# A change to a kernel

A Trainium2 kernel in raw Bass. Each change is traced through the code before it is run; then its result is given, and at the end why.

## The inputs

From the reference program:

~~~python
kernel_name = 'mk_xattn_ffn_d2_seqx_r4_804a04'
~~~

The reference program's inputs, by name, type and shape:

~~~text
x: float32 [4, 512, 256]
ctx_1024: float32 [4, 512, 256]
mask_Bx16xSxS2_ff0: float32 [4, 16, 512, 512]
L0_xattn_W_q: float32 [256, 512]
L0_xattn_W_k: float32 [256, 512]
L0_xattn_W_v: float32 [256, 256]
L0_xattn_W_o: float32 [256, 256]
L0_xattn_lambda_q1: float32 [16, 16]
L0_xattn_lambda_k1: float32 [16, 16]
L0_xattn_lambda_q2: float32 [16, 16]
L0_xattn_lambda_k2: float32 [16, 16]
L0_xattn_rms_scale: float32 [16]
L0_ffn_router_W: float32 [256, 8]
L0_ffn_router_b: float32 [8]
L0_ffn_W1: float32 [8, 256, 1024]
L0_ffn_b1: float32 [8, 1024]
L0_ffn_W2: float32 [8, 1024, 256]
L0_ffn_b2: float32 [8, 256]
L1_xattn_ln_l_w: float32 [256]
L1_xattn_ln_l_b: float32 [256]
L1_xattn_ln_c_w: float32 [256]
L1_xattn_ln_c_b: float32 [256]
L1_xattn_Wq: float32 [256, 1024]
L1_xattn_Wkv: float32 [256, 2048]
L1_xattn_Wo: float32 [1024, 256]
L1_xattn_bo: float32 [256]
L1_ffn_w1: float32 [1024, 256]
L1_ffn_conv_w: float32 [1024, 1, 3]
L1_ffn_conv_b: float32 [1024]
L1_ffn_w2: float32 [256, 1024]
~~~

## The kernel

This version passes the check below. Parts that the changes do not touch are left out, as marked.

~~~python
from contextlib import ExitStack
import numpy as np
import concourse.bass as bass
from concourse import mybir
F32 = mybir.dt.float32
BF16 = mybir.dt.bfloat16
I32 = mybir.dt.int32
ALU = mybir.AluOpType
ACT = mybir.ActivationFunctionType
AX = mybir.AxisListType
P = 128
BATCH, SEQ, DIM = 4, 512, 256
TOK_TILES = SEQ // P
ALL_TILES = BATCH * TOK_TILES
DK = DIM // P
# ... lines 16 to 42 left out
    def done(self, instruction):
        instruction.then_inc(self.sem, 1)
        self.n += 1
        return self.n
    def wait(self, n=None):
        n = self.n if n is None else n
        at = self.base + n
        self.eng.wait_ge(self.sem, at if self.turn is None else self.turn * self.per_turn + at)
def flat(ap):
    return ap.rearrange("p a n -> p (a n)")
def diff_attention(nc, ctx_outer, T, A):
    with ExitStack() as ctx:
        def sb(name, shape, dt=F32):
            return ctx.enter_context(nc.sbuf_tensor("a_" + name, shape, dt))
        def sem(name):
            return ctx_outer.enter_context(nc.semaphore("a_" + name))
        psum = [ctx.enter_context(nc.psum_tensor(f"a_bank{i}", [P, 512], F32)) for i in range(8)]
        score_ps, turn_ps, value_ps, job_ps = psum[0:4], psum[4:6], psum[6], psum[7]
        x_res, ident = T["x_res"], T["ident"]
        HALF = TOK_TILES // 2
        SCALE = 1.0 / float(np.sqrt(DH))
        PARTS = 3
        wq = sb("wq", [P, DK, FEATS])
        wk = sb("wk", [P, DK, FEATS])
        wv = sb("wv", [P, DK, DIM])
        wo = sb("wo", [P, DK, DIM])
# ... lines 69 to 84 left out
        oT = sb("oT", [P, DK, SEQ])
# ... lines 86 to 94 left out
        moments = sb("moments", [P, ALL_TILES, 2])
# ... lines 96 to 105 left out
        S = {n: sem(n) for n in names}
# ... lines 107 to 124 left out
        def planned(u, first, last, delay=0):
# ... lines 126 to 147 left out
        with nc.Block() as block:
# ... lines 149 to 322 left out
            def _(act):
# ... lines 324 to 338 left out
                def root(batches):
                    act.activation(rstd[:, 0, batches], moments[:, batches, 1], ACT.Sqrt, bias=T["eps"][:, :]).then_inc(S["act_setup"], 1)
# ... lines 341 to 383 left out
            def _(dve):
# ... lines 385 to 411 left out
                def split(i, c, bank=job_ps):
                    dve.wait_ge(S["part1"], c * 8 + i + 1)
                    if not (isinstance(c, int) and c == 0 and i < 1):
                        dve.wait_ge(S["part3"], c * 8 + i)
                    dve.scalar_tensor_tensor(out=rest[:, :], in0=bank[:, :], scalar=SCALE if i % 2 else 1.0,
                                             in1=part[:, i % 2, 0, :], op0=ALU.mult, op1=ALU.subtract).then_inc(S["rest_ready"], 1)
# ... lines 418 to 485 left out
                def add_out(i, c):
                    dve.wait_ge(S["wo_mm"], c * 2 + i + 1)
                    xq = flat(xv[:, one(c), i * 2 * DIM:(i + 1) * 2 * DIM])
# ... lines 489 to 551 left out
def layernorm_all(dve, own, sem_stats, sem_std, std_at, x_res, stats, moments, rstd, out, sem_batch=None):
# ... lines 553 to 567 left out
def experts(nc, ctx_outer, T, A):
    with ExitStack() as ctx:
        def sb(name, shape, dt=F32):
            return ctx.enter_context(nc.sbuf_tensor("b_" + name, shape, dt))
        def sem(name):
            return ctx_outer.enter_context(nc.semaphore("b_" + name))
        psum = [ctx.enter_context(nc.psum_tensor(f"b_bank{i}", [P, 512], F32)) for i in range(8)]
        x_res, ident = T["x_res"], T["ident"]
        stats = sb("stats", [P, ALL_TILES, 6])
        moments = sb("moments", [P, ALL_TILES, 2])
# ... lines 578 to 588 left out
        before = sb("before", [P, P], BF16)
# ... lines 590 to 620 left out
        S = {n: sem(n) for n in names}
        EB, NTILE = EXPERTS, ALL_TILES
        with nc.Block() as block:
# ... lines 624 to 669 left out
            def _(pe):
# ... lines 671 to 704 left out
                with pe.Fori(0, SLOT_TILES // 2) as i:
# ... lines 706 to 713 left out
                    def down(r):
                        pe.wait_ge(S["relu_act"], 2 * i + r + 1)
                        pe.wait_ge(S["relu_dve"], 2 * i + r + 1)
                        pe.wait_ge(S["all_w2_in"], 16 * EXPERTS)
                        for f in range(FF_TILES):
                            mm = pe.matmul(psum[6 + r][:, 0:DIM], hiddenT[:, r, f, :], flat(w2_all[:, bass.ds(experts_now[r] * FF_TILES + f, 1), :]),
                                           start=f == 0, stop=f == FF_TILES - 1)
                        mm.then_inc(S["y_mm"], 1)
# ... lines 722 to 762 left out
            def _(dve):
# ... lines 764 to 789 left out
                at, step = 0, 1
                while step < NTILE:
                    dve.tensor_copy(cum[:, 1 - at, 0:step, :], cum[:, at, 0:step, :])
                    do(dve.tensor_tensor(cum[:, 1 - at, step:, :], cum[:, at, step:, :], cum[:, at, 0:NTILE - step, :], ALU.add))
                    at, step = 1 - at, 2 * step
# ... lines 795 to 798 left out
                here, step = 1, 1
                while step < EB:
                    dve.tensor_copy(need[:, 3 - here, 0:step], need[:, here, 0:step])
                    do(dve.tensor_tensor(need[:, 3 - here, step:], need[:, here, step:], need[:, here, 0:EB - step], ALU.add))
                    here, step = 3 - here, 2 * step
# ... lines 804 to 855 left out
HD = 64
INNER = HEADS * HD
PAIRS = HEADS // 2
CLIP = 11.0
HID = 1024
HID_TILES = HID // P
ROUND = 1.5 * 2.0 ** 23
QMAX = 127.0
HALF_PAIRS = PAIRS // 2
def cross_attention_and_ffn(nc, ctx_outer, T, A, out):
    with ExitStack() as ctx:
        def sb(name, shape, dt=F32):
            return ctx.enter_context(nc.sbuf_tensor("c_" + name, shape, dt))
        def sem(name):
            return ctx_outer.enter_context(nc.semaphore("c_" + name))
        score_ps = ctx.enter_context(nc.psum_tensor("c_scores", [P, 4, 512], F32))
        value_ps = ctx.enter_context(nc.psum_tensor("c_values", [P, 2, 512], F32))
        sum_ps = ctx.enter_context(nc.psum_tensor("c_sums", [P, 512], F32))
        bank = ctx.enter_context(nc.psum_tensor("d_bank", [P, 512], F32))
        x_res, ident = T["x_res"], T["ident"]
        SCALE = HD ** -0.5
        QUARTER = SEQ // TOK_TILES
        wq = sb("wq", [P, DK, INNER])
        wkv = sb("wkv", [P, DK, 2 * INNER])
        wo = sb("wo", [P, PAIRS, DIM])
        bo = sb("bo", [P, DIM])
        ln_col = sb("ln_col", [P, 4, DK])
        stats = sb("stats", [P, ALL_TILES, 6])
        moments, rstd = T["moments"], T["rstd"]
        now = sb("now", [P, 2, 12])
        rows = sb("rows", [P, TOK_TILES, DIM])
        rowsT = sb("rowsT", [P, DK, SEQ])
        qT = sb("qT", [P, PAIRS, SEQ])
        oT = qT
# ... lines 890 to 893 left out
        key_sum = sb("key_sum", [P, 2, 2, SEQ])
# ... lines 895 to 898 left out
        w1T = sb("w1T", [P, DK, HID], BF16)
        w2T = sb("w2T", [P, HID_TILES, DIM], BF16)
        ones = sb("ones", [P, P])
        taps = sb("taps", [P, 4, HID_TILES])
# ... lines 903 to 907 left out
        d_rstd = sb("d_rstd", [P, 2, TOK_TILES])
        tok = sb("tok", [P, 4, TOK_TILES])
        tok2 = sb("tok2", [P, 4, TOK_TILES])
# ... lines 911 to 922 stand in the diff
            return act_h[:, f // 2, :].bitcast(BF16)[:, (f % 2) * SEQ:(f % 2 + 1) * SEQ]
# ... lines 924 to 934 stand in the diff
        ACT_JOBS, DVE_JOBS, N_JOBS = copied("a", len(JOBS)), copied("d", len(JOBS)), len(JOBS)
        EARLY = range(len(EARLY_JOBS))
        LATE = range(len(EARLY_JOBS), N_JOBS)
        STEPS = PAIRS * TOK_TILES
# ... lines 939 to 950 stand in the diff
            return bass.ds(b, 1)
        def over_batches(eng, body):
# ... lines 953 to 956 left out
        with nc.Block() as block:
# ... lines 958 to 996 left out
                sp.wait_ge(T["stored"], 16 * BATCH)
            @block.gpsimd
# ... lines 999 to 1006 stand in the diff
                s.then_inc(S["ones_ready"], 1)
                for t in range(ALL_TILES):
# ... lines 1009 to 1024 stand in the diff
                    pool.tensor_tensor(xb, xb, bo[:, :].rearrange("p (a n) -> p a n", a=1).broadcast_to([P, TOK_TILES, DIM]), ALU.add).then_inc(S["bo_added"], 1)
                    for p in range(PAIRS):
                        acc = key_sum[:, p % 2, :, :]
                        for k in range(1, TOK_TILES):
                            if k > 1:
                                own.wait()
                            elif not (first and p < 2):
                                pool.wait_ge(S["sums"], b * PAIRS + p - 1)
                            pool.wait_ge(S["exp"], b * STEPS + p * TOK_TILES + k + 1)
                            begin = prob[:, p % 2, 0, :, :] if k == 1 else acc
                            s = pool.tensor_tensor(acc, begin, prob[:, p % 2, k, :, :], ALU.add)
# ... lines 1036 to 1049 stand in the diff
                def job(b, first, j):
                    kind, f, _ = JOBS[j]
                    to = score_ps[:, j % 4, :]
                    upto = max(j - 3, {"ctx": 0, "k": 2, "v": 2, "lat": 0, "q": JOB_AT["lat", 1] + 1}[kind])
# ... lines 1054 to 1062 left out
                        pe.wait_ge(S["lat_ready"], b + 1)
                    if kind in ("lat", "ctx"):
                        for q in range(TOK_TILES):
# ... lines 1066 to 1072 stand in the diff
                    else:
                        t, half = f // 2, f % 2
                        for k in range(DK):
# ... lines 1076 to 1096 left out
                def key_sums(b, first, g):
                    pe.wait_ge(S["summed"], b * PAIRS + g + 1)
                    if g % HALF_PAIRS == 0 and not (first and g == 0):
                        pe.wait_ge(S["recip_ready"], b * 2 + g // HALF_PAIRS)
                    for m in range(2):
# ... lines 1102 to 1115 stand in the diff
                        pe.transpose(bank[:, j * HID_TILES:(j + 1) * HID_TILES], tap_rows[:, j, :], ident[0:HID_TILES, 0:HID_TILES])
                    pe.wait_ge(S["w_summed"], 4)
                    pe.matmul(bank[:, P:P + 4], ones[:, :], w_sum[:, :], start=True, stop=True).then_inc(S["bank_written"], 1)
                def turn_weight(n):
                    i, a, c = turned_weight(n)
                    pe.wait_ge(S["tern_ready"], 1 if i else 2)
                    pe.wait_ge(S["bank_read"], n + 1)
                    for r in range(4):
                        f = 4 * c + r
# ... lines 1125 to 1147 stand in the diff
                    for q in range(TOK_TILES):
                        mm = pe.transpose(bank[:, q * P:(q + 1) * P], top[:, 0, q * P:(q + 1) * P], ident[:, :])
                    mm.then_inc(S["bank_written"], 1)
                def down(b, half):
                    if half == 0:
                        pe.wait_ge(S["hq_ready"], b * HID_TILES)
                    pe.wait_ge(S["bank_read"], use(b, Y + half))
                    for t in range(2):
                        q = 2 * half + t
                        for f in range(HID_TILES):
                            mm = pe.matmul(bank[:, t * DIM:(t + 1) * DIM], hq(f)[:, q * P:(q + 1) * P], w2T[:, f, :],
                                           start=f == 0, stop=f == HID_TILES - 1)
                    mm.then_inc(S["bank_written"], 1)
# ... lines 1161 to 1165 left out
                def body(b, first, last):
# ... lines 1167 to 1173 left out
                    pe.wait_ge(S["pro_dve"], (b + 1) * DVE_JOBS)
                    for p in range(PAIRS + 1):
                        for k in range(0, TOK_TILES, 2):
# ... lines 1177 to 1183 stand in the diff
                                values(b, first, p - 1, k + 1)
                            if p == HALF_PAIRS + 2 and k == 0:
                                key_sums(b, first, HALF_PAIRS)
                        if p and p != HALF_PAIRS + 1:
                            key_sums(b, first, p - 1)
                    if not last:
                        for j in EARLY:
# ... lines 1191 to 1193 left out
                            if first and j in WEIGHT_AFTER:
                                turn_weight(WEIGHT_AFTER[j])
                            if not first and j == TOP_AFTER:
# ... lines 1197 to 1208 stand in the diff
                for k in range(DK):
                    turn_xq(BATCH, k)
# ... lines 1211 to 1216 stand in the diff
                down(BATCH, 1)
            @block.scalar
            def _(act):
                def root(i, src):
                    act.wait_ge(S["stats_ready"], i + 1)
                    act.activation(rstd[:, i, 0, :], src, ACT.Sqrt, bias=T["eps"][:, :]).then_inc(S["std_ready"], 1)
                act.wait_ge(S["ln_in"], 64 * DK)
                def copy_job(b, j):
                    kind, f, engines = JOBS[j]
                    from_bank = score_ps[:, j % 4, :]
# ... lines 1227 to 1232 stand in the diff
                        s = act.copy(v[:, f // 2, (f % 2) * 512:(f % 2 + 1) * 512], from_bank)
                    s.then_inc(S["pro_act"], 1)
                def evict(b, g):
                    act.wait_ge(S["values"], b * STEPS + (g + 1) * TOK_TILES)
                    act.copy(oT[:, g, :], value_ps[:, g % 2, :]).then_inc(S["evicted"], 1)
                def copy_weight(n):
# ... lines 1239 to 1244 left out
                    s.then_inc(S["bank_read"], 1)
                def token_root(b):
                    act.wait_ge(S["d_stats_ready"], b)
# ... lines 1248 to 1274 stand in the diff
                        act.activation(flat(side[:, :, :]), w_raw[:, i, c * 1024:(c + 1) * 1024], ACT.Abs, accum_out=w_sum[:, 2 * i + c:2 * i + c + 1]
                                       ).then_inc(S["w_summed"], 1)
                        act.wait_ge(S["w_summed"], 2 * i + c + 1)
                def body(b, first, last):
# ... lines 1279 to 1282 left out
                    for p in range(PAIRS):
                        for k in range(TOK_TILES):
                            n = p * TOK_TILES + k
                            act.wait_ge(S["clipped"], b * STEPS + n + 1)
                            tile = prob[:, p % 2, k, :, :]
# ... lines 1288 to 1295 stand in the diff
                    else:
                        for f in range(HID_TILES - 1):
                            silu(b, f)
# ... lines 1299 to 1302 left out
                    for j in [] if last else EARLY:
                        if j == 2 and not first:
                            silu(b, HID_TILES - 1)
# ... lines 1306 to 1325 stand in the diff
                def do(instruction):
                    own.done(instruction)
                    own.wait()
# ... lines 1329 to 1359 left out
                do(dve.tensor_tensor(moments[:, 1, :, 0], moments[:, 0, :, 1], rstd[:, 0, 1, :], ALU.mult))
                dve.tensor_tensor(moments[:, 1, :, 1], moments[:, 1, :, 0], rstd[:, 0, 1, :], ALU.mult).then_inc(S["stats_ready"], 1)
                dve.wait_ge(S["std_ready"], 2)
# ... lines 1363 to 1378 stand in the diff
                        if k == 0:
                            dve.wait_ge(S["summed"], b * PAIRS + p - 1)
                    dve.wait_ge(S["scores"], b * STEPS + p * TOK_TILES + k + 1)
                    dve.tensor_scalar(prob[:, p % 2, k, :, :], score_ps[:, 2 * (k % 2):2 * (k % 2) + 2, :], -CLIP, CLIP, ALU.max, ALU.min
                                      ).then_inc(S["clipped"], 1)
# ... lines 1384 to 1392 left out
                def normalise(b, g):
                    if g % HALF_PAIRS == 0:
                        dve.wait_ge(S["recip_in"], (b * 2 + g // HALF_PAIRS + 1) * 32)
                    dve.wait_ge(S["evicted"], b * PAIRS + g + 1)
                    dve.tensor_tensor(oT[:, g, :], oT[:, g, :], recip_b[:, g % HALF_PAIRS, :], ALU.mult).then_inc(S["normed"], 1)
                def add_out(b):
                    dve.wait_ge(S["bo_added"], b + 1)
                    for h in range(2):
                        dve.wait_ge(S["wo_mm"], 2 * b + h + 1)
                        xq = flat(xv[:, one(b), h * 512:(h + 1) * 512])
                        dve.tensor_tensor(xq, value_ps[:, h, :], xq, ALU.add).then_inc(S["wo_added"], 1)
                def weights_ternary():
# ... lines 1405 to 1408 left out
                    dve.tensor_scalar(taps[:, 0:3, :].rearrange("p j f -> p (j f)"), bank[:, 0:3 * HID_TILES], w_inv[:, 0:1], None, ALU.mult
                                      ).then_inc(S["bank_read"], 1)
                    do(dve.reciprocal(w_scale[:, :], w_inv[:, :]))
                    for i in (1, 0):
                        do(dve.tensor_scalar(w_raw[:, i, :], w_raw[:, i, :], w_scale[:, i:i + 1], ROUND, ALU.mult, ALU.add))
# ... lines 1414 to 1420 stand in the diff
                def tokens_moments(b):
                    for q in range(TOK_TILES):
                        s = dve.bn_aggr(d_moments[:, q, :], d_stats[:, q, :])
                    s.then_inc(S["d_stats_ready"], 1)
                def tokens_normalise(b):
                    dve.wait_ge(S["d_std_ready"], b)
                    do(dve.reciprocal(d_rstd[:, 1, :], d_rstd[:, 0, :]))
                    for q in range(TOK_TILES):
                        s = dve.tensor_scalar(z[:, q, :], flat(xv[:, one(b - 1), q * DIM:(q + 1) * DIM]),
                                              d_moments[:, q, 0:1], d_rstd[:, 1, q:q + 1], ALU.subtract, ALU.mult)
                    do(s)
                    do(dve.tensor_reduce(tok[:, 0, :], z[:, :, :], AX.X, ALU.max, apply_absolute_value=True))
                def tokens_scale(b):
                    do(dve.tensor_scalar(tok[:, 0, :], tok[:, 0, :], 1e-5, None, ALU.max))
                    own.done(dve.tensor_scalar(tok[:, 3, :], tok[:, 0, :], 1.0 / QMAX, None, ALU.mult))
                    do(dve.reciprocal(tok[:, 1, :], tok[:, 0, :]))
                    do(dve.tensor_scalar(tok[:, 2, :], tok[:, 1, :], QMAX, None, ALU.mult))
                def tokens_round(b):
                    for q in range(TOK_TILES):
                        s = dve.tensor_scalar(z[:, q, :], z[:, q, :], tok[:, 2, q:q + 1], ROUND, ALU.mult, ALU.add)
                    do(s)
                    dve.tensor_scalar(z[:, :, :], z[:, :, :], ROUND, None, ALU.subtract).then_inc(S["xq_ready"], 1)
                def spread_out(name, column):
# ... lines 1444 to 1458 stand in the diff
                                               apply_absolute_value=True))
                def top_both(b):
                    own.wait()
                    dve.tensor_tensor(top[:, 0, :], top[:, 0, :], top[:, 1, :], ALU.max).then_inc(S["top_done"], 1)
                def token_scales(b):
                    dve.wait_ge(S["bank_written"], use(b, TOP) + 1)
                    dve.tensor_reduce(tok2[:, 0, :], bank[:, :].rearrange("p (q n) -> p q n", n=P), AX.X, ALU.max).then_inc(S["bank_read"], 1)
                    dve.wait_ge(S["bank_read"], use(b, TOP) + 1)
                    do(dve.tensor_scalar(tok2[:, 0, :], tok2[:, 0, :], 1e-5, None, ALU.max))
                    own.done(dve.tensor_scalar(tok2[:, 3, :], tok2[:, 0, :], w_inv[:, 1:2], 1.0 / QMAX, ALU.mult, ALU.mult))
                    do(dve.reciprocal(tok2[:, 1, :], tok2[:, 0, :]))
# ... lines 1470 to 1569 stand in the diff
        T["x_res"] = ctx.enter_context(nc.sbuf_tensor("x_res", [P, ALL_TILES, DIM], F32))
        T["ident"] = ctx.enter_context(nc.sbuf_tensor("ident", [P, P], F32))
        T["eps"] = ctx.enter_context(nc.sbuf_tensor("eps", [P, 1], F32))
        T["slot"] = ctx.enter_context(nc.sbuf_tensor("slot", [P, ALL_TILES], I32))
        T["gate"] = ctx.enter_context(nc.sbuf_tensor("gate", [P, ALL_TILES], F32))
        T["moments"] = ctx.enter_context(nc.sbuf_tensor("moments", [P, 3, ALL_TILES, 2], F32))
        T["rstd"] = ctx.enter_context(nc.sbuf_tensor("rstd", [P, 3, 2, ALL_TILES], F32))
        T["zeros"] = ctx.enter_context(nc.sbuf_tensor("zeros", [P, DIM], F32))
        T["slots_zeroed"] = ctx.enter_context(nc.semaphore("slots_zeroed"))
        T["x_sorted"] = nc.dram_tensor("x_sorted", (FETCHED_TILES * P, DIM), F32, kind="Internal").ap()
        T["zero_count"] = 16 * FETCHED_TILES
        T["ident_ready"] = ctx.enter_context(nc.semaphore("ident_ready"))
        T["stored"] = ctx.enter_context(nc.semaphore("stored"))
# ... lines 1583 to 1609 left out
~~~

## The check

Each version is built for the chip and then run in the instruction-level simulator with its race detector on. The run must end, and the outputs must be finite and agree with the reference within bounds. A version can fail by a data race, a semaphore race, a deadlock, NaN or inf, wrong values, a read of memory that it has not written, or a refusal by the build. The simulator fills memory that was never written with NaN and refuses most reads of bytes that still belong to an earlier tile.

## Change 1, to the kernel above

~~~diff
--- before.py
+++ after.py
@@ -911,12 +911,12 @@
         spread = sb("spread", [P, TOK_TILES, P])
         undo = sb("undo", [P, SEQ])
         xqT = sb("xqT", [P, DK, SEQ], BF16)
-        h_pad = sb("h_pad", [P, 2, SEQ + 2])
+        latT = sb("latT", [P, DK, SEQ])
         side = sb("side", [P, 2, SEQ])
         act_h = sb("act_h", [P, HID_TILES, SEQ])
         top = sb("top", [P, 2, SEQ])
+        scaled = key_sum[:, 0, :, :]
         z = flat(side[:, :, :]).rearrange("p (q d) -> p q d", d=DIM)
-        up = top[:, 1, :]
         w_raw = flat(act_h[:, :, :]).rearrange("p (i n) -> p i n", i=2)
         tap_rows, tap_raw = spread[0:HID_TILES, :, :], undo[0:HID_TILES, 0:3 * P]
         def hq(f):
@@ -924,11 +924,11 @@
         names = ("w_in wkv_in ln_in bo_in stats_ready std_ready ones_ready ctx_in lat_ready ctx_ready bo_added "
                  "pro_mm pro_act pro_dve scores exp clipped summed values evicted sums recip_ready recip_out recip_in normed wo_mm wo_added dve_own pool_own "
                  "ffn_in taps_in w_summed rows_ready tern_ready bank_written bank_read "
-                 "d_stats_ready d_std_ready xq_ready undo_spread centre side_added conv_done silu top_done up_spread scaled_even hq_ready").split()
+                 "d_stats_ready d_std_ready xq_ready undo_spread wide_scaled centre silu top_done up_spread hq_ready tail_written tail_read").split()
         S = {n: sem(n) for n in names}
         gathered = [sem(f"gathered{g}") for g in range(BATCH)]
-        EARLY_JOBS = [("ctx", 0, "a"), ("ctx", 1, "a")] + [("k", f, "a") for f in range(PAIRS)] + [("v", f, "a") for f in range(8)]
-        JOBS = EARLY_JOBS + [("lat", 0, "d"), ("lat", 1, "d")] + [("q", f, "d") for f in range(PAIRS)]
+        EARLY_JOBS = [("ctx", 0, "a"), ("ctx", 1, "a")] + [("k", f, "a") for f in range(PAIRS)] + [("v", f, "a") for f in range(8)] + [("lat", 0, "a"), ("lat", 1, "a")]
+        JOBS = EARLY_JOBS + [("q", f, "d") for f in range(PAIRS)]
         JOB_AT = {(kind, f): j for j, (kind, f, _) in enumerate(JOBS)}
         def copied(engine, upto):
             return sum(engine in e for _, _, e in JOBS[:upto])
@@ -939,12 +939,17 @@
         WEIGHT_USES = 9
         XQ, UNDO, H, TOP, UP, Y, USES = 0, 2, 3, 11, 12, 13, 15
         def use(b, i):
-            return b * USES + (WEIGHT_USES - USES + i)
+            return b * USES + (WEIGHT_USES - USES + i) - (TOP if b is BATCH else 0)
+        def ring(n):
+            return score_ps[:, n % 4, :]
+        def wide_bank(b, f):
+            return ring(H + f) if b is BATCH else bank[:, :]
         def turned_weight(n):
             i, n = 1 - n // 4, n % 4
             return (i, n // 2, n % 2)
-        XQ_AFTER = {JOB_AT["q", 4]: 0, JOB_AT["q", 6]: 1}
+        XQ_AFTER = {JOB_AT["q", 5]: 0, JOB_AT["q", 6]: 1}
         TOP_AFTER, UP_AFTER = JOB_AT["k", 7], JOB_AT["v", 4]
+        DOWN_AFTER = (3, 6)
         TOTAL_AFTER = JOB_AT["ctx", 1]
         WEIGHT_AFTER = {JOB_AT["v", f]: f for f in range(8)}
         def one(b):
@@ -999,8 +1004,7 @@
             def _(pool):
                 own = Steps(pool, S["pool_own"])
                 pool.memset(pair_ones[:, :, :], 0.0)
-                pool.memset(ones[:, :], 1.0)
-                own.done(pool.memset(h_pad[:, :, :], 0.0))
+                own.done(pool.memset(ones[:, :], 1.0))
                 own.wait()
                 for j in range(HALF_PAIRS):
                     s = pool.memset(pair_ones[:, j, 16 * j:16 * (j + 1)], 1.0)
@@ -1009,16 +1013,6 @@
                     pool.indirect_dma_start(y_tok[:, t, :], None, T["y_sorted"], bass.IndirectOffsetOnAxis(T["slot"][:, t:t + 1], 0)
                                             ).then_inc(gathered[t // TOK_TILES], 16)
                 pool.wait_ge(S["bo_in"], 16)
-                def add_side(b, f):
-                    pool.wait_ge(S["centre"], b * HID_TILES + (f + 1 - HID_TILES))
-                    pool.tensor_tensor(act_h[:, f, :], act_h[:, f, :], side[:, f % 2, :], ALU.add).then_inc(S["side_added"], 1)
-                def scale_even(b):
-                    for n in range(HID_TILES // 2):
-                        if n == 0:
-                            pool.wait_ge(S["bank_read"], use(b, UP) + 1)
-                        else:
-                            pool.wait_ge(S["hq_ready"], b * HID_TILES + (2 * n - 1 - HID_TILES))
-                        pool.tensor_tensor(side[:, 0, :], up, act_h[:, 2 * n, :], ALU.mult).then_inc(S["scaled_even"], 1)
                 def body(b, first, last):
                     pool.wait_ge(S["lat_ready"], b + 1)
                     xb = x_res[:, bass.ds(b * TOK_TILES, TOK_TILES), :]
@@ -1036,14 +1030,7 @@
                             if k < TOK_TILES - 1:
                                 own.done(s)
                         s.then_inc(S["summed"], 1)
-                        if not first:
-                            add_side(b, p)
-                    if not first:
-                        scale_even(b)
                 over_batches(pool, own.over_turns(BATCH - 2, PAIRS * 2, body))
-                for f in range(HID_TILES):
-                    add_side(BATCH, f)
-                scale_even(BATCH)
             @block.tensor
             def _(pe):
                 pe.wait_ge(S["ones_ready"], 1)
@@ -1066,7 +1053,7 @@
                             mm = pe.transpose(to[:, q * P:(q + 1) * P], rows[:, q, f * P:(f + 1) * P], ident[:, :])
                     elif kind == "q":
                         for k in range(DK):
-                            mm = pe.matmul(to, wq[:, k, f * P:(f + 1) * P], rowsT[:, k, :], start=k == 0, stop=k == DK - 1)
+                            mm = pe.matmul(to, wq[:, k, f * P:(f + 1) * P], latT[:, k, :], start=k == 0, stop=k == DK - 1)
                     elif kind == "k":
                         for k in range(DK):
                             mm = pe.matmul(to, wkv[:, k, f * P:(f + 1) * P], rowsT[:, k, :], start=k == 0, stop=k == DK - 1)
@@ -1102,14 +1089,13 @@
                         mm = pe.matmul(sum_ps[m * HD:(m + 1) * HD, :], pair_ones[:, g % HALF_PAIRS, :], key_sum[:, g % 2, m, :],
                                        start=g % HALF_PAIRS == 0, stop=g % HALF_PAIRS == HALF_PAIRS - 1)
                     mm.then_inc(S["sums"], 1)
-                def project_out(b):
+                def project_out(b, half):
                     pe.wait_ge(S["normed"], (b + 1) * PAIRS)
-                    for q in range(TOK_TILES):
+                    for q in range(2 * half, 2 * half + 2):
                         for k in range(PAIRS):
-                            mm = pe.matmul(value_ps[:, q // 2, (q % 2) * DIM:(q % 2 + 1) * DIM], oT[:, k, q * P:(q + 1) * P], wo[:, k, :],
+                            mm = pe.matmul(value_ps[:, half, (q % 2) * DIM:(q % 2 + 1) * DIM], oT[:, k, q * P:(q + 1) * P], wo[:, k, :],
                                            start=k == 0, stop=k == PAIRS - 1)
-                        if q % 2:
-                            mm.then_inc(S["wo_mm"], 1)
+                    mm.then_inc(S["wo_mm"], 1)
                 def weights_total():
                     pe.wait_ge(S["rows_ready"], 1)
                     for j in range(4):
@@ -1125,23 +1111,41 @@
                         src = w_raw[:, 1, a * HID + f * P:a * HID + (f + 1) * P] if i else w_raw[:, 0, f * DIM + a * P:f * DIM + (a + 1) * P]
                         mm = pe.transpose(bank[:, r * P:(r + 1) * P], src, ident[:, :])
                     mm.then_inc(S["bank_written"], 1)
+                def free_ring(n):
+                    if n < 4:
+                        pe.wait_ge(S["clipped"], BATCH * STEPS)
+                    else:
+                        pe.wait_ge(S["tail_read"], n - 3)
                 def turn_xq(b, k):
                     pe.wait_ge(S["xq_ready"], b)
-                    pe.wait_ge(S["bank_read"], use(b, XQ + k))
+                    if b is BATCH:
+                        free_ring(XQ + k)
+                    else:
+                        pe.wait_ge(S["bank_read"], use(b, XQ + k))
+                    to = ring(XQ + k) if b is BATCH else bank[:, :]
                     for q in range(TOK_TILES):
-                        mm = pe.transpose(bank[:, q * P:(q + 1) * P], z[:, q, k * P:(k + 1) * P], ident[:, :])
-                    mm.then_inc(S["bank_written"], 1)
+                        mm = pe.transpose(to[:, q * P:(q + 1) * P], z[:, q, k * P:(k + 1) * P], ident[:, :])
+                    mm.then_inc(S["tail_written" if b is BATCH else "bank_written"], 1)
                 def turn_spread(b, name, i):
+                    tail = b is BATCH and i == UNDO
                     pe.wait_ge(S[name], b)
-                    pe.wait_ge(S["bank_read"], use(b, i))
+                    if tail:
+                        free_ring(i)
+                    else:
+                        pe.wait_ge(S["bank_read"], use(b, i))
+                    to = ring(i) if tail else bank[:, :]
                     for q in range(TOK_TILES):
-                        mm = pe.transpose(bank[:, q * P:(q + 1) * P], spread[:, q, :], ident[:, :])
-                    mm.then_inc(S["bank_written"], 1)
+                        mm = pe.transpose(to[:, q * P:(q + 1) * P], spread[:, q, :], ident[:, :])
+                    mm.then_inc(S["tail_written" if tail else "bank_written"], 1)
                 def wide(b, f):
-                    pe.wait_ge(S["bank_read"], use(b, H + f))
+                    if b is BATCH:
+                        pe.wait_ge(S["tail_read"], XQ + DK)
+                        free_ring(H + f)
+                    else:
+                        pe.wait_ge(S["bank_read"], use(b, H + f))
                     for k in range(DK):
-                        mm = pe.matmul(bank[:, :], w1T[:, k, f * P:(f + 1) * P], xqT[:, k, :], start=k == 0, stop=k == DK - 1)
-                    mm.then_inc(S["bank_written"], 1)
+                        mm = pe.matmul(wide_bank(b, f), w1T[:, k, f * P:(f + 1) * P], xqT[:, k, :], start=k == 0, stop=k == DK - 1)
+                    mm.then_inc(S["tail_written" if b is BATCH else "bank_written"], 1)
                 def turn_top(b):
                     pe.wait_ge(S["top_done"], b)
                     pe.wait_ge(S["bank_read"], use(b, TOP))
@@ -1177,7 +1181,7 @@
                             if p < PAIRS:
                                 scores(b, p * TOK_TILES + k)
                                 scores(b, p * TOK_TILES + k + 1)
-                            if p < PAIRS and k == 0 and not first:
+                            if p < PAIRS and k == 2 and not first:
                                 wide(b, p)
                             if p:
                                 values(b, first, p - 1, k)
@@ -1197,12 +1201,14 @@
                                 turn_top(b)
                             if not first and j == UP_AFTER:
                                 turn_spread(b, "up_spread", UP)
-                        project_out(b)
+                        project_out(b, 0)
+                        project_out(b, 1)
                     else:
+                        project_out(b, 0)
                         turn_top(b)
+                        project_out(b, 1)
                         turn_spread(b, "up_spread", UP)
-                        project_out(b)
-                    if not first:
+                    if not (first or last):
                         down(b, 0)
                         down(b, 1)
                 over_batches(pe, body)
@@ -1211,6 +1217,8 @@
                 turn_spread(BATCH, "undo_spread", UNDO)
                 for f in range(HID_TILES):
                     wide(BATCH, f)
+                    if f in DOWN_AFTER:
+                        down(BATCH - 1, DOWN_AFTER.index(f))
                 turn_top(BATCH)
                 turn_spread(BATCH, "up_spread", UP)
                 down(BATCH, 0)
@@ -1227,6 +1235,8 @@
                     act.wait_ge(S["pro_mm"], b * N_JOBS + j + 1)
                     if kind == "ctx":
                         s = act.activation(rowsT[:, f, :], from_bank, ACT.Identity, scale=ln_col[:, 2, f:f + 1], bias=ln_col[:, 3, f:f + 1])
+                    elif kind == "lat":
+                        s = act.activation(latT[:, f, :], from_bank, ACT.Identity, scale=ln_col[:, 0, f:f + 1], bias=ln_col[:, 1, f:f + 1])
                     elif kind == "k":
                         s = act.copy(kT[:, f, :], from_bank)
                     else:
@@ -1248,27 +1258,34 @@
                     act.activation(d_rstd[:, 0, :], d_moments[:, :, 1], ACT.Sqrt, bias=T["eps"][:, :]).then_inc(S["d_std_ready"], 1)
                 def copy_xq(b):
                     for k in range(DK):
-                        act.wait_ge(S["bank_written"], use(b, XQ + k) + 1)
-                        act.copy(xqT[:, k, :], bank[:, :]).then_inc(S["bank_read"], 1)
+                        if b is BATCH:
+                            act.wait_ge(S["tail_written"], XQ + k + 1)
+                            act.copy(xqT[:, k, :], ring(XQ + k)).then_inc(S["tail_read"], 1)
+                        else:
+                            act.wait_ge(S["bank_written"], use(b, XQ + k) + 1)
+                            act.copy(xqT[:, k, :], bank[:, :]).then_inc(S["bank_read"], 1)
                 def copy_undo(b):
-                    act.wait_ge(S["bank_written"], use(b, UNDO) + 1)
-                    act.copy(undo[:, :], bank[:, :]).then_inc(S["bank_read"], 1)
-                def copy_up(b):
-                    act.wait_ge(S["bank_written"], use(b, UP) + 1)
-                    act.copy(up, bank[:, :]).then_inc(S["bank_read"], 1)
-                def outer_taps(b, f):
-                    act.wait_ge(S["bank_read"], use(b, H + f) + 1)
-                    act.activation(act_h[:, f, :], h_pad[:, f % 2, 1:SEQ + 1], ACT.Identity, scale=taps[:, 1, f:f + 1], bias=taps[:, 3, f:f + 1])
-                    if f >= 2:
-                        act.wait_ge(S["side_added"], b * HID_TILES + (f - 1 - HID_TILES))
-                    act.activation(side[:, f % 2, :], h_pad[:, f % 2, 0:SEQ], ACT.Copy, scale=taps[:, 0, f:f + 1]).then_inc(S["centre"], 1)
+                    if b is BATCH:
+                        act.wait_ge(S["tail_written"], UNDO + 1)
+                        act.copy(undo[:, :], ring(UNDO)).then_inc(S["tail_read"], 1)
+                    else:
+                        act.wait_ge(S["bank_written"], use(b, UNDO) + 1)
+                        act.copy(undo[:, :], bank[:, :]).then_inc(S["bank_read"], 1)
+                def centre(b, f):
+                    act.wait_ge(S["wide_scaled"], b * HID_TILES + (f + 1 - HID_TILES))
+                    act.activation(act_h[:, f, :], wide_bank(b, f), ACT.Identity, scale=taps[:, 1, f:f + 1], bias=taps[:, 3, f:f + 1]
+                                   ).then_inc(S["centre"], 1)
                 def silu(b, f):
-                    act.wait_ge(S["conv_done"], b * HID_TILES + (f + 1 - HID_TILES))
+                    if b is BATCH:
+                        act.wait_ge(S["tail_read"], H + f + 1)
+                    else:
+                        act.wait_ge(S["bank_read"], use(b, H + f) + 1)
                     act.activation(act_h[:, f, :], act_h[:, f, :], ACT.Silu).then_inc(S["silu"], 1)
                 for j in EARLY:
+                    if j == JOB_AT["lat", 0]:
+                        root(0, moments[:, 0, :, 1])
+                        root(1, moments[:, 1, :, 1])
                     copy_job(0, j)
-                root(0, moments[:, 0, :, 1])
-                root(1, moments[:, 1, :, 1])
                 act.wait_ge(S["ffn_in"], 32)
                 for i in range(2):
                     for c in range(2):
@@ -1288,8 +1305,8 @@
                             act.activation(tile, tile, ACT.Exp).then_inc(S["exp"], 1)
                             if k == 0 and p >= 2:
                                 evict(b, p - 2)
-                            if k == 1 and not first:
-                                outer_taps(b, p)
+                            if k == 3 and not first:
+                                centre(b, p)
                     if first:
                         evict(b, PAIRS - 2)
                         evict(b, PAIRS - 1)
@@ -1306,20 +1323,17 @@
                         copy_job(b + 1, j)
                         if first and j in WEIGHT_AFTER:
                             copy_weight(WEIGHT_AFTER[j])
-                        if not first and j == UP_AFTER:
-                            copy_up(b)
                     if last:
                         silu(b, HID_TILES - 1)
-                        copy_up(b)
                 over_batches(act, body)
                 token_root(BATCH)
                 copy_xq(BATCH)
                 copy_undo(BATCH)
                 for f in range(HID_TILES):
-                    outer_taps(BATCH, f)
-                for f in range(HID_TILES):
-                    silu(BATCH, f)
-                copy_up(BATCH)
+                    centre(BATCH, f)
+                    if f:
+                        silu(BATCH, f - 1)
+                silu(BATCH, HID_TILES - 1)
             @block.vector
             def _(dve):
                 own = Steps(dve, S["dve_own"])
@@ -1363,16 +1377,11 @@
                 do(dve.reciprocal(rstd[:, 1, 1, :], rstd[:, 1, 0, :]))
                 do(dve.tensor_tensor(rstd[:, 1, 1, :], rstd[:, 1, 1, :], rstd[:, 0, 1, :], ALU.mult))
                 ready_lat(0)
-                dve.wait_ge(S["ln_in"], 64 * DK)
                 def copy_job(b, j):
                     kind, f, engines = JOBS[j]
                     from_bank = score_ps[:, j % 4, :]
                     dve.wait_ge(S["pro_mm"], b * N_JOBS + j + 1)
-                    if kind == "lat":
-                        s = dve.tensor_scalar(rowsT[:, f, :], from_bank, ln_col[:, 0, f:f + 1], ln_col[:, 1, f:f + 1], ALU.mult, ALU.add)
-                    else:
-                        s = dve.tensor_scalar(qT[:, f, :], from_bank, SCALE, None, ALU.mult)
-                    s.then_inc(S["pro_dve"], 1)
+                    dve.tensor_scalar(qT[:, f, :], from_bank, SCALE, None, ALU.mult).then_inc(S["pro_dve"], 1)
                 def clip(b, p, k):
                     if p >= 2:
                         dve.wait_ge(S["values"], b * STEPS + (p - 2) * TOK_TILES + k + 1)
@@ -1414,7 +1423,6 @@
                         do(dve.tensor_scalar(w_raw[:, i, :], w_raw[:, i, :], ROUND + 1.0, ROUND - 1.0, ALU.min, ALU.max))
                         dve.tensor_scalar(w_raw[:, i, :], w_raw[:, i, :], ROUND, None, ALU.subtract).then_inc(S["tern_ready"], 1)
                 def tokens_stats(b):
-                    dve.wait_ge(S["wo_added"], b * 2)
                     for q in range(TOK_TILES):
                         s = dve.bn_stats(d_stats[:, q, :], flat(xv[:, one(b - 1), q * DIM:(q + 1) * DIM]))
                     own.done(s)
@@ -1444,15 +1452,23 @@
                     dve.tensor_tensor(spread[:, :, :], ones[:, :].rearrange("p (a n) -> p a n", a=1).broadcast_to([P, TOK_TILES, P]),
                                       column.rearrange("p (t a) -> p t a", a=1).broadcast_to([P, TOK_TILES, P]), ALU.mult).then_inc(S[name], 1)
                 def scale_wide(b, f):
-                    dve.wait_ge(S["bank_written"], use(b, H + f) + 1)
-                    if f >= 2:
-                        dve.wait_ge(S["centre"], b * HID_TILES + (f - 1 - HID_TILES))
-                        dve.wait_ge(S["conv_done"], b * HID_TILES + (f - 1 - HID_TILES))
-                    dve.tensor_tensor(h_pad[:, f % 2, 1:SEQ + 1], bank[:, :], undo[:, :], ALU.mult).then_inc(S["bank_read"], 1)
+                    if b is BATCH:
+                        dve.wait_ge(S["tail_written"], H + f + 1)
+                        if f == 0:
+                            dve.wait_ge(S["tail_read"], UNDO + 1)
+                    else:
+                        dve.wait_ge(S["bank_written"], use(b, H + f) + 1)
+                    to = wide_bank(b, f)
+                    dve.tensor_tensor(to, to, undo[:, :], ALU.mult).then_inc(S["wide_scaled"], 1)
+                def first_tap(b, f):
+                    dve.wait_ge(S["centre"], b * HID_TILES + (f + 1 - HID_TILES))
+                    own.done(dve.scalar_tensor_tensor(out=act_h[:, f, 1:SEQ], in0=wide_bank(b, f)[:, 0:SEQ - 1], scalar=taps[:, 0, f:f + 1],
+                                                      in1=act_h[:, f, 1:SEQ], op0=ALU.mult, op1=ALU.add))
                 def last_tap(b, f):
-                    dve.wait_ge(S["side_added"], b * HID_TILES + (f + 1 - HID_TILES))
-                    dve.scalar_tensor_tensor(out=act_h[:, f, :], in0=h_pad[:, f % 2, 2:SEQ + 2], scalar=taps[:, 2, f:f + 1], in1=act_h[:, f, :],
-                                             op0=ALU.mult, op1=ALU.add).then_inc(S["conv_done"], 1)
+                    own.wait()
+                    dve.scalar_tensor_tensor(out=act_h[:, f, 0:SEQ - 1], in0=wide_bank(b, f)[:, 1:SEQ], scalar=taps[:, 2, f:f + 1],
+                                             in1=act_h[:, f, 0:SEQ - 1], op0=ALU.mult, op1=ALU.add
+                                             ).then_inc(S["tail_read" if b is BATCH else "bank_read"], 1)
                 def top_half(b, c):
                     dve.wait_ge(S["silu"], b * HID_TILES + (4 * (c + 1) - HID_TILES))
                     own.done(dve.tensor_reduce(top[:, c, :], act_h[:, 4 * c:4 * (c + 1), :].rearrange("p f n -> p n f"), AX.X, ALU.max,
@@ -1470,100 +1486,124 @@
                     do(dve.tensor_scalar(tok2[:, 2, :], tok2[:, 1, :], QMAX, None, ALU.mult))
                     spread_out("up_spread", tok2[:, 2, :])
                 def quantise(b):
+                    dve.wait_ge(S["bank_written"], use(b, UP) + 1)
                     for n in range(HID_TILES // 2):
-                        g = 2 * n
-                        if n == 0:
+                        for r in range(2):
+                            s = dve.tensor_tensor(scaled[:, r, :], bank[:, :], act_h[:, 2 * n + r, :], ALU.mult)
+                            if n == HID_TILES // 2 - 1 and r:
+                                s.then_inc(S["bank_read"], 1)
+                            else:
+                                own.done(s)
+                        own.wait()
+                        if n == HID_TILES // 2 - 1:
                             dve.wait_ge(S["bank_read"], use(b, UP) + 1)
-                        own.done(dve.tensor_tensor(side[:, 1, :], up, act_h[:, g + 1, :], ALU.mult))
-                        dve.wait_ge(S["scaled_even"], b * (HID_TILES // 2) + (n + 1 - HID_TILES // 2))
-                        own.wait()
-                        dve.tensor_scalar(hq(g), side[:, 0, :], ROUND, ROUND, ALU.add, ALU.subtract).then_inc(S["hq_ready"], 1)
-                        dve.tensor_scalar(hq(g + 1), side[:, 1, :], ROUND, ROUND, ALU.add, ALU.subtract).then_inc(S["hq_ready"], 1)
-                        dve.wait_ge(S["hq_ready"], b * HID_TILES + (g + 2 - HID_TILES))
-                def add_ffn(b):
-                    for q in range(TOK_TILES):
-                        if q % 2 == 0:
-                            dve.wait_ge(S["bank_written"], use(b, Y + q // 2) + 1)
+                        for r in range(2):
+                            dve.tensor_scalar(hq(2 * n + r), scaled[:, r, :], ROUND, ROUND, ALU.add, ALU.subtract).then_inc(S["hq_ready"], 1)
+                        dve.wait_ge(S["hq_ready"], b * HID_TILES + (2 * n + 2 - HID_TILES))
+                def add_ffn(b, half):
+                    dve.wait_ge(S["bank_written"], use(b, Y + half) + 1)
+                    for t in range(2):
+                        q = 2 * half + t
                         xq = flat(xv[:, one(b - 1), q * DIM:(q + 1) * DIM])
-                        s = dve.scalar_tensor_tensor(out=xq, in0=bank[:, (q % 2) * DIM:(q % 2 + 1) * DIM], scalar=tok2[:, 3, q:q + 1], in1=xq,
+                        s = dve.scalar_tensor_tensor(out=xq, in0=bank[:, t * DIM:(t + 1) * DIM], scalar=tok2[:, 3, q:q + 1], in1=xq,
                                                      op0=ALU.mult, op1=ALU.add)
-                        if q % 2:
-                            s.then_inc(S["bank_read"], 1)
+                    s.then_inc(S["bank_read"], 1)
                 def prepare(b, step):
                     if step == 0:
-                        tokens_stats(b)
+                        tokens_normalise(b)
                     elif step == 1:
-                        tokens_moments(b)
-                        tokens_normalise(b)
+                        tokens_scale(b)
                     elif step == 2:
-                        tokens_scale(b)
+                        spread_out("undo_spread", tok[:, 3, :])
                     elif step == 3:
-                        spread_out("undo_spread", tok[:, 3, :])
-                    elif step == 4:
                         tokens_round(b)
-                PREPARE_BEFORE = {JOB_AT["lat", 0]: 0, JOB_AT["q", 0]: 1, JOB_AT["q", 1]: 2, JOB_AT["q", 2]: 3, JOB_AT["q", 3]: 4}
+                PREPARE_BEFORE = {JOB_AT["q", 0]: 0, JOB_AT["q", 1]: 1, JOB_AT["q", 2]: 2, JOB_AT["q", 3]: 3}
                 def body(b, first, last):
                     for j in LATE:
                         if not first and j in PREPARE_BEFORE:
                             prepare(b, PREPARE_BEFORE[j])
-                        if not first and j == JOB_AT["lat", 1]:
-                            own.wait()
                         copy_job(b, j)
                     for p in range(PAIRS):
                         for k in range(TOK_TILES):
                             clip(b, p, k)
-                            if k == 0 and not first:
-                                scale_wide(b, p)
-                            if k == 2 and p and not first:
-                                last_tap(b, p - 1)
+                            if not first:
+                                if k == 0 and p:
+                                    first_tap(b, p - 1)
+                                elif k == 1 and p:
+                                    last_tap(b, p - 1)
+                                elif k == 2:
+                                    scale_wide(b, p)
                             if p == HALF_PAIRS + 1:
                                 invert(b, first, 0, k)
-                            if p == PAIRS - 1:
-                                normalise(b, k)
                         if p == 2 and not last:
                             ready_ctx(b + 1)
                     if not first:
+                        first_tap(b, HID_TILES - 1)
                         last_tap(b, HID_TILES - 1)
-                        top_half(b, 0)
+                    for g in range(HALF_PAIRS):
+                        normalise(b, g)
                     for k in range(TOK_TILES):
                         invert(b, first, 1, k)
                     if first:
                         weights_ternary()
                     else:
+                        top_half(b, 0)
+                        if not last:
+                            top_half(b, 1)
+                            top_both(b)
+                    for g in range(HALF_PAIRS, PAIRS):
+                        normalise(b, g)
+                    if last:
                         top_half(b, 1)
                         top_both(b)
-                    for g in range(HALF_PAIRS, PAIRS):
-                        normalise(b, g)
-                    if not first:
-                        token_scales(b)
                     if not last:
                         ready_lat(b + 1)
                     if not first:
+                        token_scales(b)
+                    if not (first or last):
                         quantise(b)
                     add_out(b)
-                    if not first:
-                        add_ffn(b)
+                    if first or last:
+                        dve.wait_ge(S["wo_added"], (b + 1) * 2)
+                        tokens_stats(b + 1)
+                        own.wait()
+                    else:
+                        dve.wait_ge(S["wo_added"], (b + 1) * 2)
+                        add_ffn(b, 0)
+                        tokens_stats(b + 1)
+                        own.wait()
+                        add_ffn(b, 1)
+                    tokens_moments(b + 1)
+                    if last:
+                        for step in range(4):
+                            if step == 2:
+                                dve.wait_ge(S["bank_written"], use(b, UP) + 1)
+                            prepare(BATCH, step)
+                        quantise(b)
                 dve.wait_ge(S["taps_in"], 32)
                 for j in range(3):
                     s = dve.tensor_copy(tap_rows[:, j, :], tap_raw.rearrange("f (p j) -> f j p", j=3)[:, j, :])
                 s.then_inc(S["rows_ready"], 1)
                 over_batches(dve, own.over_turns(BATCH - 2, DVE_CD, body))
-                for step in range(5):
-                    prepare(BATCH, step)
-                    if step == 0:
-                        own.wait()
                 for f in range(HID_TILES):
                     scale_wide(BATCH, f)
                     if f:
+                        first_tap(BATCH, f - 1)
                         last_tap(BATCH, f - 1)
+                    if f == 3:
+                        add_ffn(BATCH - 1, 0)
+                    if f == 6:
+                        top_half(BATCH, 0)
+                first_tap(BATCH, HID_TILES - 1)
                 last_tap(BATCH, HID_TILES - 1)
-                top_half(BATCH, 0)
+                add_ffn(BATCH - 1, 1)
                 top_half(BATCH, 1)
                 top_both(BATCH)
                 token_scales(BATCH)
                 quantise(BATCH)
-                add_ffn(BATCH)
-DVE_CD = 2 + 2 + 1 + 3 + 4 + 1 + 2 + 4 + 4
+                add_ffn(BATCH, 0)
+                add_ffn(BATCH, 1)
+DVE_CD = 4 + 1 + 3 + 1 + 4 + 8 + 2 + 7 + 4
 def program(nc, A, out):
     with ExitStack() as ctx:
         T = {}
~~~

### Trace

1. Hunks in order.
   - Buffers: `h_pad` and `up` go. `latT` is added, `scaled` aliases `key_sum[:, 0]`, and `hq` stays as it was.
   - Names and jobs: `wide_scaled`, `tail_written` and `tail_read` replace three semaphores. The `lat` jobs move to ACT and to EARLY.
   - Helpers: `use` subtracts TOP for the tail. `ring`, `wide_bank` and `DOWN_AFTER = (3, 6)` are added.
   - Pool: `add_side`, `scale_even` and the `h_pad` memset go.
   - PE: `q` reads `latT`, `project_out` is halved, the tail uses score banks, and `down(BATCH - 1, ...)` moves among the tail `wide` calls.
   - ACT: `centre` replaces `outer_taps`, `copy_up` goes, and the roots come before `lat`.
   - DVE: in-place PSUM scaling, `first_tap`/`last_tap`, a new `quantise`, halved `add_ffn`, and a reordered body and tail.

2. Does `latT` have its writer before `q`? ACT's `kind == "lat"` branch writes both slices with `ln_col` columns 0 and 1, after `act.wait_ge(S["ln_in"], 64 * DK)`. The order of JOBS is still ctx, k, v, lat, q, so `lat` keeps indices 18 and 19 and `q` starts at 20. `q` has `upto` of at least JOB_AT["lat", 1] + 1 = 20, and `copied` re-counts the engines. For batch 0 the roots now precede job 18, so the std values that the latent normalisation needs exist before ACT waits on `lat`. The body of `job`'s count wait is left out. The printed indices agree with the new assignment.

3. Steady-state conv at p = 3. PE issues scores (3,2) and (3,3), then `wide(b, 3)`, which waits for `bank_read` from `last_tap(2)`. DVE runs that at p = 3, k = 1, before it needs `wide` at k = 2. `scale_wide` posts `wide_scaled`, ACT's `centre` at k = 3 waits for it, and DVE's `first_tap(3)` at p = 4, k = 0 waits on `centre`. ACT and DVE therefore take turns on the bank and no cycle forms. `first_tap` ends in `own.done` and `last_tap` opens with `own.wait()`, so the same-engine write to `act_h` is covered too.

4. Operands of the new conv. `dve.tensor_tensor(to, to, undo)` has one PSUM input and one SBUF input and writes fp32 to PSUM. The Trainium skill's PSUM page permits one PSUM tensor input and 4-byte writes from VectorE. Without padding, `first_tap` covers outputs 1..511 from inputs 0..510, and `last_tap` covers outputs 0..510 from inputs 1..511. Both edges match zero padding.

5. Is `scaled` free when `quantise` writes it? It is the even `key_sum` slot. `quantise(b)` follows `invert(b, first, 1, k)`, whose printed call sits after all key sums of the batch; its wait lines are left out. The next Pool write needs `exp` of batch b+1, which follows DVE clips issued after `quantise` has waited on `hq_ready`. On the printed side the reuse is ordered.

6. `DVE_CD` for a middle turn: `do`/`own.done` counts are normalise 1+4 writes closed by one `do`, then reduce, then scale, stats and so on. The helpers are: tokens_normalise 3, tokens_scale 4, tokens_round 1, taps 8, top 2, token_scales 4, quantise 7, tokens_stats 1. These sum to 30. The constant is 4+1+3+1+4+8+2+7+4 = 34. The remaining 4 must come from the left-out lines behind `ready_ctx` and `ready_lat`, which cannot be counted here.

7. Tail counts. `use(BATCH, TOP)` = 60 - 6 + 11 - 11 = 54, and `use(3, Y)` = 45 - 6 + 13 = 52. So `down(3, 0)` and `down(3, 1)` are uses 52 and 53, then TOP is 54. These agree. Tail ring index: XQ 0 and 1, UNDO 2, H 3..10. `free_ring(6)` for `wide(4, 3)` waits `tail_read` >= 3, which is the undo copy. `free_ring(7)` waits 4, which is `last_tap(0)`.

8. Spread reuse in the last body: before step 2, DVE waits `bank_written` >= `use(b, UP) + 1`, so PE has read the up spread before the undo spread overwrites it. That closes the concern. `tok2[:, 3]` of batch 3 lives until `add_ffn(BATCH - 1, 1)`, and `token_scales(BATCH)` comes after that.

9. Where do the quantised values of batch 3 live until `down(3, ...)` reads them? `hq(f)` returns `act_h[:, f // 2, :].bitcast(BF16)[...]`. So hq(0) and hq(1) fill `act_h[:, 0, :]`, and hq(6) and hq(7) fill `act_h[:, 3, :]`. DVE's `quantise(b)` at the end of the last body writes them.

10. Who writes `act_h` next? ACT's tail runs `centre(BATCH, f)`: `act.activation(act_h[:, f, :], wide_bank(b, f), ...)`. Its only wait is `wide_scaled` >= 32 + f + 1 - 8, which is 25 for f = 0. That increment comes from `scale_wide(BATCH, 0)`, which waits for `tail_written` >= 4 and `tail_read` >= 3. Neither count says anything about `down(3, 0)`.

11. Where does PE read? It issues `wide(4, 0)`, 1, 2 and 3, then `down(3, 0)`. `wide(4, 3)` waits only for `tail_read` >= 3. After `wide(4, 0)` completes, DVE scales bank 3 and ACT overwrites `act_h[:, 0, :]` while PE works through wides 1 to 3 and then reads hq(0) and hq(1) from the same bytes. Could another wait order them? DVE's `add_ffn(BATCH - 1, 0)` waits for `down(3, 0)`, but only at f == 3, after `scale_wide` 0..3 and so after the permits for `centre` 0..3. The waits inside `down` concern `hq_ready` (24, long met) and `bank_read`. Nothing orders ACT's write against PE's read.

12. `down(3, 1)` is worse. `wide(4, 6)` has ring index 9 and waits `tail_read` >= 6, that is `last_tap(2)`. So `centre` 0, 1 and 2 have certainly replaced hq(0) to hq(5) with fp32 conv values before tokens 256..511 of batch 3 are multiplied by `w2T`. Values would be damaged as well, but only after the unordered pair of step 11.

13. Weighing. The steady-state pipeline, the counters and the PSUM hand-offs trace clean where printed. Postponing `down(BATCH - 1, ...)` into the tail, while `hq` still shares `act_h[:, 0:4]` with the tail's `centre`, leaves a PE read and ACT and DVE writes on the same SBUF bytes with no ordering. It is met on `down(3, 0)` on any schedule, before any output comparison. The forecast is a data race, with wrong values behind it.

Verdict before the run: it fails with a data race (chance of passing: 4 in 100).

### Result

The version failed with a data race.

~~~text
RaceCondition: Single-core race (core 0)
WRITE(c_act_h) without proper synchronization with prior op READ(c_act_h) which is PE instruction #4157, but this WRITE is only synchronized with PE instructions through #4150.
Prior Instruction I-11050 :  PE Matmult wait:S[c_bank_read]>=52 out=[dt.float32@d_bank_set:[[512, 128], [1, 256]]] in=[dt.bfloat16@c_w2T_set:[[2048, 128], [1, 256]], dt.bfloat16@c_act_h_set:[[8192, 128], [1, 128]]] start_tensor_calc=True stop_tensor_calc=False tile_size=(128, 128) tile_position=(0, 0) 
Current Instruction I-11782 : ACT Activation wait:S[c_wide_scaled]>=25 out=[dt.float32@c_act_h_set:[[4096, 128], [1, 512]]] in=[dt.float32@c_scores_set+1536:[[2048, 128], [1, 512]], dt.float32@c_taps_set+24:[[32, 128], [1, 1]], dt.float32@c_taps_set+8:[[32, 128], [1, 1]], 0] func=ActivationFunctionType.Identity  update:S[c_centre]++1
~~~

## Trying a fix

Steps 9 to 11 found this fault: the ACT write with `c_wide_scaled` >= 25 is `centre(BATCH, 0)`, and PE #4157, with `c_bank_read` >= 52 = `use(3, Y)`, belongs to `down(3, 0)`. PE is ordered only through #4150. A repair must keep batch 3's `hq` outside `act_h`; `qT` is free then.

~~~diff
--- before.py
+++ after.py
@@ -920,6 +920,6 @@
         w_raw = flat(act_h[:, :, :]).rearrange("p (i n) -> p i n", i=2)
         tap_rows, tap_raw = spread[0:HID_TILES, :, :], undo[0:HID_TILES, 0:3 * P]
-        def hq(f):
-            return act_h[:, f // 2, :].bitcast(BF16)[:, (f % 2) * SEQ:(f % 2 + 1) * SEQ]
+        def hq(f, src=act_h):
+            return src[:, f // 2, :].bitcast(BF16)[:, (f % 2) * SEQ:(f % 2 + 1) * SEQ]
         names = ("w_in wkv_in ln_in bo_in stats_ready std_ready ones_ready ctx_in lat_ready ctx_ready bo_added "
                  "pro_mm pro_act pro_dve scores exp clipped summed values evicted sums recip_ready recip_out recip_in normed wo_mm wo_added dve_own pool_own "
@@ -1160,5 +1160,5 @@
                         q = 2 * half + t
                         for f in range(HID_TILES):
-                            mm = pe.matmul(bank[:, t * DIM:(t + 1) * DIM], hq(f)[:, q * P:(q + 1) * P], w2T[:, f, :],
+                            mm = pe.matmul(bank[:, t * DIM:(t + 1) * DIM], hq(f, qT if b is BATCH - 1 else act_h)[:, q * P:(q + 1) * P], w2T[:, f, :],
                                            start=f == 0, stop=f == HID_TILES - 1)
                     mm.then_inc(S["bank_written"], 1)
@@ -1486,5 +1486,5 @@
                     do(dve.tensor_scalar(tok2[:, 2, :], tok2[:, 1, :], QMAX, None, ALU.mult))
                     spread_out("up_spread", tok2[:, 2, :])
-                def quantise(b):
+                def quantise(b, src=act_h):
                     dve.wait_ge(S["bank_written"], use(b, UP) + 1)
                     for n in range(HID_TILES // 2):
@@ -1499,5 +1499,5 @@
                             dve.wait_ge(S["bank_read"], use(b, UP) + 1)
                         for r in range(2):
-                            dve.tensor_scalar(hq(2 * n + r), scaled[:, r, :], ROUND, ROUND, ALU.add, ALU.subtract).then_inc(S["hq_ready"], 1)
+                            dve.tensor_scalar(hq(2 * n + r, src), scaled[:, r, :], ROUND, ROUND, ALU.add, ALU.subtract).then_inc(S["hq_ready"], 1)
                         dve.wait_ge(S["hq_ready"], b * HID_TILES + (2 * n + 2 - HID_TILES))
                 def add_ffn(b, half):
@@ -1580,5 +1580,5 @@
                                 dve.wait_ge(S["bank_written"], use(b, UP) + 1)
                             prepare(BATCH, step)
-                        quantise(b)
+                        quantise(b, qT)
                 dve.wait_ge(S["taps_in"], 32)
                 for j in range(3):
~~~

The last body's `quantise` and both `down(BATCH - 1, ...)` calls now use `qT`. `add_out(3)` has waited for `wo_mm` >= 8, so PE's reads of `oT`, the same bytes, are over. `hq_ready` >= 24 still orders the new reads, and no count or space changes. The postponed `down` calls stay in place. The risk is a second fault later in the tail, which the race hid, or a left-out user of `qT`; the printed tail counts agree. Chance of passing: 86 in 100.

The patched version passed the check.

The pass confirms the separate storage in the simulator; the patched version was not run on a chip. The patch cures the fault. It keeps the postponed `down` calls and adds no wait, so it gives up no printed overlap, and no second place needs mending. One claim is too strong: "A repair must keep batch 3's `hq` outside `act_h`". Issuing both `down` calls ahead of the tail's `wide` calls, with their `add_ffn` moved to match, would order the pair too. A wait in `centre` alone would not do: `centre(BATCH, 0)` would have to wait for `down(3, 1)`, which PE issues after `wide(BATCH, 6)`, and that waits for `last_tap(BATCH, 2)` and so for `centre(BATCH, 2)`, a deadlock.

## Why change 1 failed

The deciding rule comes from the code and the message: a write must be ordered after earlier reads of its bytes, or must go to other bytes. The Trainium skill's architecture page calls such unsynced access a real hazard. Before the change PE issued both `down` calls in the last body, ahead of the tail's `wide`, and `outer_taps(BATCH, f)` waited for a `bank_read` count that follows that `wide`. A chip would be harmed: the code itself makes `down(3, 1)` read overwritten tiles. Chip not run.

The trace in hindsight. Steps 9 to 11 decided it and hold in their finding: where `hq` lives, `centre`'s only wait, and the late `down`.

One detail of step 11 does not hold as stated: `hq_ready` at 24 need not be "long met" when PE reaches `down(3, 0)`. In the last body `xq_ready` is posted before `quantise(b)`, and `wide(BATCH, 0)` to `wide(BATCH, 3)` wait for nothing that `quantise` posts, so PE may still have to wait there. The finding stands, because `scale_wide(BATCH, 0)` follows `quantise(b)` on DVE and no count that ACT waits on up to `centre(BATCH, 0)` covers the reads of `down`. Steps 8, 9 and 12 also name the batch loosely: 3 is the argument `b`, and by `one(b - 1)` in `add_ffn` the tokens are those of batch index 2. The shared bytes are the same.

Step 12's certain overwrite is the same placement fault, met later. The patched version does not have it, since `centre` writes `act_h` while `down(3, 1)` reads `qT`. The printed message shows only the first pair, so wrong values from it are not run. Step 2's count wait, step 5's `invert` waits and the 4 counts left in step 6 (34 against 30) rested on left-out lines. The patched version leaves those lines unchanged, so its pass settles them in the simulator only.

To carry over. When a read is postponed past the writers of a later phase, check whether its operand shares bytes with what they write (here bf16 `hq` inside `act_h`). Find for each such writer a chain of waits that orders it after the postponed reads, and check that the chain closes no cycle, or give the operand bytes that are dead by then.
